# A change to a kernel

A Trainium2 kernel in raw Bass. Each change is traced through the code before it is run; then its result is given, and at the end why.

## The inputs

From the reference program:

~~~python
kernel_name = 'mk_flamingo_gated_d2_seqx_r4_0a4cf0'
~~~

The reference program's inputs, by name, type and shape:

~~~text
x: float32 [2, 1024, 256]
ctx_1024: float32 [2, 77, 256]
mask_BxS2_bf0: bool [2, 77]
g_xattn: float32 [2]
g_ffn: float32 [2]
L0_xattn_Wq: float32 [256, 256]
L0_xattn_bq: float32 [256]
L0_xattn_Wk: float32 [256, 256]
L0_xattn_bk: float32 [256]
L0_xattn_Wv: float32 [256, 256]
L0_xattn_bv: float32 [256]
L0_ffn_w_gate: float32 [768, 256]
L0_ffn_w_up: float32 [768, 256]
L0_ffn_w_down: float32 [256, 768]
L1_xattn_Wq: float32 [256, 256]
L1_xattn_bq: float32 [256]
L1_xattn_Wk: float32 [256, 256]
L1_xattn_bk: float32 [256]
L1_xattn_Wv: float32 [256, 256]
L1_xattn_bv: float32 [256]
L1_xattn_Wo: float32 [256, 256]
L1_xattn_bo: float32 [256]
L1_xattn_logit_scale: float32 [16]
L1_xattn_bias_table: float32 [257, 16]
L1_ffn_w_red: float32 [256, 16]
L1_ffn_wg: float32 [8, 16]
L1_ffn_W1: float32 [8, 256, 512]
L1_ffn_b1: float32 [8, 512]
L1_ffn_W2: float32 [8, 512, 256]
L1_ffn_b2: float32 [8, 256]
~~~

## The kernel

This version passes the check below. Parts that the changes do not touch are left out, as marked.

~~~python
import numpy as np
import concourse.bass as bass
from concourse import mybir
from contextlib import ExitStack
F32 = mybir.dt.float32
BF16 = mybir.dt.bfloat16
I16 = mybir.dt.int16
I32 = mybir.dt.int32
U8 = mybir.dt.uint8
ALU = mybir.AluOpType
ACT = mybir.ActivationFunctionType
AX = mybir.AxisListType
ds = bass.ds
P = 128
NB, S, D = 2, 1024, 256
NT = NB * S // P
TB = S // P
KEYS = 77
CH = D // P
H, HD = 16, 16
HK = H * KEYS
HQ = 4
HQK = HQ * KEYS
NQ = H // HQ
VE = 2 * HD
F = 768
FJ = F // P
BLK = 32
QB = 512
NQB = NB * S // QB
# ... lines 31 to 35 left out
MAXD = 128
NEAR = 2
EXT = NEAR * P + KEYS - 1
# ... lines 39 to 46 left out
NEG = -(2.0 ** 126)
# ... lines 48 to 52 left out
class Signals:
    def __init__(self, sem):
# ... lines 55 to 58 left out
        self.ld_l1 = sem("ld_l1")
        self.ld_ext = sem("ld_ext")
        self.ld_near = sem("ld_near")
# ... lines 62 to 85 left out
        self.ext_sb = sem("ext_sb")
# ... lines 87 to 134 left out
        self.p_done = sem("p_done")
        self.tq_p = sem("tq_p")
        self.no_done = sem("no_done")
# ... lines 138 to 145 left out
        self.near_sb = sem("near_sb")
        self.const_sb = sem("const_sb")
# ... lines 148 to 209 left out
    def link(self, ins):
        self.eng.wait_ge(self.sem, self.mark(ins))
# ... lines 212 to 217 left out
def flamingo_kernel(nc, a, out):
    ctx = ExitStack()
    with ctx:
        def sb(name, shape, dt=F32):
            return ctx.enter_context(nc.sbuf_tensor(name, shape, dt))
# ... lines 223 to 227 left out
        ext_d = nc.dram_tensor("bias_by_distance", [H, EXT], F32).ap()
# ... lines 229 to 231 left out
        BIGU = sb("big_u", [P, FJ * NB * S])
        TMP = sb("tmp", [P, 6144])
        FW = sb("ffn_w", [P, 4608])
        GT = BIGG[:, :].rearrange("p (j n) -> p j n", j=FJ)
        UT_ = BIGU[:, :].rearrange("p (j n) -> p j n", j=FJ)
        def part(reg, off, shape, dt=F32):
            n = int(np.prod(shape[1:]))
            words = n if dt in (F32, I32) else n // 2
            v = reg[0:shape[0], off:off + words]
            if dt != F32:
                v = v.bitcast(dt)
            if len(shape) == 3:
                v = v.rearrange("p (a b) -> p a b", a=shape[1])
            if len(shape) == 4:
                v = v.rearrange("p (a b c) -> p a b c", a=shape[1], b=shape[2])
            return v
        ident = sb("ident", [P, P])
        flipb = sb("flipb", [P, P], BF16)
        ones = sb("ones", [P, P])
        onesb = sb("onesb", [P, P], BF16)
        before = sb("before", [P, P], BF16)
        headof = sb("headof", [P, 8])
        expand = sb("expand", [H, D])
# ... lines 255 to 271 left out
        CTX = part(BIGU, 8192, [KEYS, NB, D])
        WK0 = part(BIGU, 0, [P, CH, D])
        WQ0 = part(BIGU, 512, [P, CH, D])
        WV0 = part(BIGU, 1024, [P, CH, D])
        bq0 = sb("bq0", [P, CH])
        bk0 = sb("bk0", [P, CH])
        bv0 = part(BIGU, 8704, [1, D])
        CTXT = part(BIGU, 8960, [P, CH, NB * KEYS])
        WQ0T = part(BIGU, 1536, [P, CH, D])
        K0T = part(BIGU, 2048, [P, CH, NB * KEYS])
        A0 = sb("a0", [P, CH, NB * KEYS])
        V0 = sb("v0", [KEYS, NB, D])
        s0 = part(BIGU, 3072, [P, 4, KEYS])
        R0 = part(BIGU, 3392, [P, NB * KEYS])
        wqm = part(BIGU, 3552, [P, CH])
        y2a = part(BIGU, 4096, [P, 4, D])
        xTa = part(BIGU, 5120, [P, CH, 4 * P])
        pa = part(BIGU, 6144, [P, 4, KEYS])
        pTa = part(BIGU, 6528, [KEYS, 4, P])
        stat = sb("stat", [P, 4, 6])
        stat0 = part(BIGU, 3568, [P, 4, 6])
# ... lines 293 to 298 left out
        WN = part(TMP, 0, [P, 18 * 8, BLK])
# ... lines 300 to 302 left out
        WNI = part(BIGU, 0, [P, 48, BLK])
# ... lines 304 to 314 left out
        ng = part(TMP, 0, [P, 2, HF], I16)
        sig = TMP[:, :].rearrange("p (a b) -> p a b", a=2)[:, :, HF:2 * HF]
        nz = part(TMP, 0, [P, 2, HF], I16)
        nu = part(TMP, HF, [P, 2, HF], I16)
        y3 = part(TMP, 0, [P, 4, D])
# ... lines 320 to 323 left out
        WO1 = sb("wo1", [P, CH, D])
        bq1 = sb("bq1", [P, CH])
        bk1 = sb("bk1", [P, CH])
        bv1 = part(FW, 1536, [1, D])
        CTXLT = part(FW, 1824, [P, CH, NB * KEYS])
        bo1 = sb("bo1", [P, D])
        ls = sb("ls", [H, 1])
        els = sb("els", [H, 1])
        hscale = sb("hscale", [H, 1])
        cscale = sb("cscale", [P, CH])
        keep8 = sb("keep8", [P, NB * KEYS], U8)
        keep = part(FW, 2388, [P, NB * KEYS])
# ... lines 336 to 342 stand in the diff
        rkeep = sb("rkeep", [P, NB])
# ... lines 344 to 355 stand in the diff
        attT = part(BIGG, 11776, [P, 2, D])
        pT = part(BIGU, 8192, [KEYS, 2, H * P])
        oT = part(TMP, 0, [P, 2, NQ * P])
        rd = sb("rd", [P, 2, H])
        mx = sb("mx", [P, 2, HQ])
        WR = part(FW, 1792, [P, CH, G])
        WRT = part(FW, 2132, [G, D])
        wg = sb("wg", [E, G])
        wg2 = sb("wg2", [E, G])
        wgn = sb("wgn", [E, G])
        wss = sb("wss", [E, 3])
        WGNT = sb("wgnT", [G, E])
        GM = sb("gm", [P, CH, 32])
        W1 = part(BIGG, 0, [P, E * CH, HID])
        W2 = part(BIGU, 0, [P, E * HJ, D])
        B1 = part(FW, 0, [P, E * HID])
        B2 = part(TMP, 0, [P, E * D])
        y4 = part(TMP, 4736, [P, 4, D])
        lT = part(BIGG, 11264, [P, 2, P])
        y4T = part(BIGG, 9216, [P, 8, D])
        LG = part(BIGU, 8192, [P, NT, E])
        LX = part(BIGU, 8320, [P, NT, E])
        LM = sb("lm", [P, NT])
        OH = part(BIGU, 8448, [P, NT, E])
        OHB = sb("onehotb", [P, NT, E], BF16)
        CUM = part(BIGU, 8704, [P, NT, E])
# ... lines 382 to 391 left out
        IN_SLOT = part(BIGU, 8832, [P, NT, NS])
        PLACE = part(BIGU, 9216, [P, NT, KINDS * NS], BF16)
        AT_ROW = part(BIGU, 10240, [P, NT, P], BF16)
        KW = KBD[:, :, :].rearrange("p n k -> p (n k)")
# ... lines 396 to 407 left out
        rb = [part(BIGG, 8192, [P, NP + 1, ROW]), part(BIGU, 8192, [P, NP, ROW])]
# ... lines 409 to 414 left out
        NPB = TB // 2
        FAR = NPB - NEAR // 2
        def position(t):
            return t // TB * TB + (t - NEAR) % TB
        def tile_at(p):
            return p // TB * TB + (p + NEAR) % TB
# ... lines 421 to 423 left out
        def _(sp):
# ... lines 425 to 437 left out
            for n, g in enumerate(("g_xattn", "g_ffn")):
                sp.dma_start(gates[:, 2 * n:2 * n + 2], row(a[g]).to_broadcast([P, 2])).then_inc(s.ld_l0, 16)
            for b in range(NB):
                sp.dma_start(X[:, b * TB:(b + 1) * TB, 0:D],
                             a["x"][b].rearrange("(t p) d -> p t d", p=P)).then_inc((s.ld_x, s.ld_x1)[b], 16)
            for n, w in enumerate(("L0_ffn_w_gate", "L0_ffn_w_up")):
                sp.dma_start(WN[:, n * 48:(n + 1) * 48, :].rearrange("p (j q) k -> p j (q k)", j=FJ),
                             a[w].rearrange("(j p) c -> p j c", p=P)).then_inc(s.ld_ffn, 16)
            sp.dma_start(WN[:, 96:144, :].rearrange("p (j q) k -> p j (q k)", j=CH),
                         a["L0_ffn_w_down"].rearrange("(j p) c -> p j c", p=P)).then_inc(s.ld_ffn, 16)
            sp.dma_start(WQ1[:, :, :], chunks(a["L1_xattn_Wq"])).then_inc(s.ld_l1, 16)
            sp.dma_start(WO1[:, :, :], chunks(a["L1_xattn_Wo"])).then_inc(s.ld_l1, 16)
            sp.dma_start(bq1[:, :], column(a["L1_xattn_bq"]), allow_slow_non_contiguous=True).then_inc(s.ld_l1, 16)
            sp.dma_start(bk1[:, :], column(a["L1_xattn_bk"]), allow_slow_non_contiguous=True).then_inc(s.ld_l1, 16)
            sp.dma_start(bo1[:, :], row(a["L1_xattn_bo"]).to_broadcast([P, D])).then_inc(s.ld_l1, 16)
# ... lines 453 to 459 stand in the diff
            sp.dma_start(tabT, a["L1_xattn_bias_table"].rearrange("r h -> h r"), allow_slow_non_contiguous=True).then_inc(s.ld_ext, 16)
            sp.wait_ge(s.ext_sb, 1)
            sp.dma_start(ext_d, ext).then_inc(s.ext_stored, 16)
            sp.wait_ge(s.gu_ps, 2 * FJ * NQB)
            sp.dma_start(CTXL, a["ctx_1024"].rearrange("b k d -> k b d")).then_inc(s.ld_late, 16)
            sp.dma_start(WK1, chunks(a["L1_xattn_Wk"])).then_inc(s.ld_late, 16)
            sp.dma_start(WV1, chunks(a["L1_xattn_Wv"])).then_inc(s.ld_late, 16)
            sp.dma_start(bv1, row(a["L1_xattn_bv"])).then_inc(s.ld_late, 16)
            sp.dma_start(WR, chunks(a["L1_ffn_w_red"])).then_inc(s.ld_late, 16)
# ... lines 469 to 479 stand in the diff
            sp.dma_start(W2.rearrange("p (e c) h -> p e c h", e=E),
                         a["L1_ffn_W2"].rearrange("e (c p) h -> p e c h", p=P)).then_inc(s.ld_w2, 16)
            sp.wait_ge(s.kbd_sb, 1)
            sp.dma_start(B1, row(a["L1_ffn_b1"].rearrange("e h -> (e h)")).to_broadcast([P, E * HID])).then_inc(s.ld_b1, 16)
            sp.wait_ge(s.x3_done, NT)
            sp.dma_start(B2, row(a["L1_ffn_b2"].rearrange("e h -> (e h)")).to_broadcast([P, E * D])).then_inc(s.ld_b2, 16)
            rows_t = rows_d.rearrange("(t p) c -> p t c", p=P)
            sp.wait_ge(s.ln_row, 1)
            sp.dma_start(rows_t[:, 0:TB, :], X[:, 0:TB, :]).then_inc(s.row_stored0, 16)
            sp.dma_start(rows_t[:, TB + NEAR:NT, :], X[:, TB + NEAR:NT, :]).then_inc(s.row_stored1, 16)
            sp.wait_ge(s.ln_row, 2)
            sp.dma_start(rows_t[:, TB:TB + NEAR, :], X[:, TB:TB + NEAR, :]).then_inc(s.row_stored2, 16)
        @block.gpsimd
        def _(pool):
# ... lines 494 to 498 left out
            pool.tensor_copy(onesb[:, :], ones[:, :])
            c.link(pool.memset(flipb[:, :], 0.0))
            c.link(pool.affine_select(out=flipb[:, :], in_=flipb[:, :], compare_op=ALU.not_equal, fill=1.0,
# ... lines 502 to 515 left out
            c.link(pool.affine_select(out=before[:, :], in_=onesb[:, :], compare_op=ALU.is_gt, fill=0.0,
# ... lines 517 to 531 left out
            def rstds(t, mv_ready, done, per):
                pool.wait_ge(mv_ready, t + 4)
                pool.sem_inc(s.pool_past, 1)
                c.link(pool.tensor_scalar(ve[:, :], mv[:, :, 1], EPS, None, ALU.add))
                pool.tensor_tensor(rstd[:, :], ve[:, :], mhalf[:, 0:4], ALU.pow).then_inc(done, 1)
            def rstds_of(a, b, ready, done, n):
                pool.wait_ge(ready, n)
                c.link(pool.tensor_scalar(ve4[:, a:b], mv4[:, a:b, 1], EPS, None, ALU.add))
                pool.tensor_tensor(rstd4[:, a:b], ve4[:, a:b], mhalf[:, a:b], ALU.pow).then_inc(done, 1)
            def quantised(n, part_):
                b = slice(48 * n, 48 * (n + 1))
                if part_ == 0:
# ... lines 544 to 546 left out
                    pool.tensor_tensor(WNI, WN[:, b, :], wrec[:, b].unsqueeze(2).to_broadcast([P, 48, BLK]),
                                       ALU.mult).then_inc(s.wsteps_sb, 1)
                else:
                    pool.wait_ge(s.wround_sb, n + 1)
                    (pool.tensor_tensor(WN[:, b, :], WNI, wscale[:, b].unsqueeze(2).to_broadcast([P, 48, BLK]),
                                              ALU.mult)).then_inc(s.wq_sb, 1)
            def rstds_a(g):
                rstds_of(4 * g, 4 * g + 4, s.mv_a, s.rstd_a, 4 * g + 4)
            rstds_a(0)
            rstds_a(1)
            for g in range(NT // 4):
                rstds(4 * g, s.mv_b, s.rstd_b, 2)
                if g < 2:
                    rstds_a(g + 2)
                if g == 0:
# ... lines 562 to 583 stand in the diff
            quantised(2, 0)
            quantised(2, 1)
            all_max(MG)
            pool.wait_ge(s.gu_ps, 2 * FJ * NQB)
            pool.tensor_copy(gap, keep8[:, :])
            pool.tensor_scalar(keepv[:, :], keepc8[:, :], -1.0, 1.0, ALU.mult, ALU.add)
            pool.tensor_scalar(keep, keep8[:, :], -1.0, 1.0, ALU.mult, ALU.add).then_inc(s.keep_sb, 1)
            all_max(MZ)
            all_max(MU)
            all_max(MP)
            pool.wait_ge(s.k1_sb, 1)
            K1B = K1T[:, :, :].rearrange("p c (b k) -> p c b k", b=NB)
            for b in range(NB):
                for ci in range(CH):
                    n = (b * CH + ci) * 8
                    last = pool.tensor_tensor(KBD[:, n:n + 8, :],
                                              K1B[:, ci, b, :].unsqueeze(1).to_broadcast([P, 8, KEYS]),
                                              headof[:, :].unsqueeze(2).to_broadcast([P, 8, KEYS]), ALU.mult)
            last.then_inc(s.kbd_sb, 1)
            with pool.Fori(0, NT // 4) as i:
                c.enter(i, 1)
                rstds(4 * i, s.mv_c, s.rstd_c, 1)
            c.leave(NT // 4)
            pool.wait_ge(s.wo_sb, 1)
# ... lines 608 to 621 stand in the diff
            pool.wait_ge(s.coef_sb, 1)
            c.link(pool.tensor_copy(vals[:, :, 2], coef[:, :]))
            c.link(pool.tensor_tensor(rest[:, :], coef[:, :], vals[:, :, 2], ALU.subtract))
            c.link(pool.tensor_copy(vals[:, :, 3], rest[:, :]))
            c.link(pool.tensor_tensor(rest[:, :], rest[:, :], vals[:, :, 3], ALU.subtract))
            pool.tensor_copy(vals[:, :, 4], rest[:, :]).then_inc(s.vals_sb, 1)
            chunk = [n for n, k in enumerate(GATHERS) for _ in range(k)]
            def gather(t):
                pool.indirect_dma_start(rb[t % 2][:, t // 2, :], None, rows_d,
                                        bass.IndirectOffsetOnAxis(gid[:, t:t + 1], 0)).then_inc(s.gathered[chunk[t]], 16)
            def rows_out(t):
                pool.wait_ge(s.res_sb, 2 + t + 1)
                pool.indirect_dma_start(out.rearrange("b s d -> (b s) d"),
                                        bass.IndirectOffsetOnAxis(sid[:, t:t + 1], 0),
# ... lines 636 to 650 left out
        def _(act):
# ... lines 652 to 683 left out
                c.link(act.activation(WNI, WNI, ACT.Copy, bias=MAGIC))
                act.activation(WNI, WNI, ACT.Copy, bias=-MAGIC).then_inc(s.wround_sb, 1)
            xT_out(0)
            weights0(0)
            xT_out(1)
            for g in range(NT // 4):
                weights0T(g)
                if g < NT // 4 - 1:
                    weights0(g + 1)
                if g < NT // 4 - 2:
                    xT_out(g + 2)
                if g == 1:
# ... lines 696 to 702 stand in the diff
            y2T_out(NT // 4 - 1)
            act.sem_inc(s.gu_sb, FJ)
            for q in range(NQB):
                copy(YT[:, :, q * QB:(q + 1) * QB], YT[:, :, q * QB:(q + 1) * QB], s.tq_y, q + 1, s.nq, bias=-MAGIC)
            act.wait_ge(s.pool_consts, 1)
            def gate_out(q, j):
                copy(GT[:, j, q * QB:(q + 1) * QB], pb[j], s.gu_ps, FJ * q + j + 1, s.gu_sb)
            for q in range(NQB):
                if q == 1:
                    rounded(1)
                if q == 2:
                    rounded(2)
                if q == 3:
                    act.activation(warm[:, :], warm[:, :], ACT.Sigmoid)
                for j in range(FJ):
# ... lines 718 to 724 stand in the diff
                c.enter(q, 2)
                for h in range(2):
                    act.wait_ge(s.z_done, 2 * q + h + 1)
                    n3 = ng[:, h, :].rearrange("p (j n) -> p j n", j=3)
                    c.link(act.activation(n3, GT[:, 3 * h:3 * h + 3, ds(q * QB, QB)], ACT.Copy,
                                          scale=sc[:, 13:14]))
                    act.activation(sig[:, h, :], ng[:, h, :], ACT.Sigmoid, scale=sc[:, 12:13]).then_inc(s.sig_done, 1)
                    for j in range(3 * h, 3 * h + 3):
                        copy(UT_[:, j, ds(q * QB, QB)], pb[j], s.gu_ps, FJ * (NQB + q) + j + 1, s.gu_sb)
            c.leave(NQB)
            for g in range(3):
                copy(FW[:, (6 + g) * 512:(7 + g) * 512], pb[g], s.wT_ps, 6 + g + 1, s.wT_sb)
# ... lines 737 to 750 left out
            for b in range(NB):
                copy(V1[:, b * H:(b + 1) * H, 0:HD], pb[5][0:KEYS, b * D:(b + 1) * D].rearrange("p (n d) -> p n d", d=HD),
# ... lines 753 to 755 left out
            def queries(t):
                act.wait_ge(s.q_ps, t + 2)
                for ci in range(CH):
                    ins = act.activation(qT[:, ci, :], pb[4][:, ci * 2 * P:(ci + 1) * 2 * P], ACT.Identity,
                                         bias=bq1[:, ci:ci + 1])
                ins.then_inc(s.q_sb, 2)
            def y3_out(q):
                for u in range(4):
                    o = position(4 * q + u) * P
                    ps = pb[u if q == NQB - 1 else 4 + u]
                    copy(YT[:, :, o:o + P], ps[:, 0:D].rearrange("p (c n) -> p c n", c=CH),
# ... lines 767 to 781 left out
            def pair(t, first=False, last=False):
                for k in range(2 * NQ):
                    if k >= 2:
                        weightsT(t, k - 2)
                    elif not first:
                        weightsT(t - 2, k + 6)
                    if k == 7:
                        heads_out(t, 0)
                        if not last:
                            queries(t + 2)
                    if k == 3 and not first:
                        heads_out(t - 2, 1)
                    e4 = e_[:, k // NQ, (k % NQ) * HQK:(k % NQ + 1) * HQK]
                    act.wait_ge(s.e_sub, NQ * t + k + 1)
                    act.activation(e4, e4, ACT.Exp).then_inc(s.e_exp, 1)
                    if k in (1, 5) and not first:
                        attended(t - 2, k // 4)
            for b in range(NB):
                pair(b * TB, first=b == 0)
                with act.Fori(1, FAR) as i:
                    pair(b * TB + 2 * i)
                pair(b * TB + 2 * FAR, last=b == NB - 1)
# ... lines 804 to 854 left out
        def _(dve):
            c = Chain(dve, s.dve_step)
            def stats(tiles, ready, after=None):
                if after is not None:
                    dve.wait_ge(*after)
                    dve.sem_inc(s.dve_past, 1)
                marks = [c.mark(dve.bn_stats(stat[:, u, :], x)) for u, x in enumerate(tiles)]
                dve.wait_ge(s.dve_step, marks[3])
                dve.sem_inc(s.dve_past, 1)
                for u in range(4):
                    dve.bn_aggr(mv[:, u, :], stat[:, u, :]).then_inc(ready, 1)
            def normalise(u, y, x):
                return dve.tensor_scalar(y, x, mv[:, u, 0:1], rstd[:, u:u + 1], ALU.subtract, ALU.mult)
# ... lines 868 to 879 left out
            def scores0(g):
                b = 4 * g // TB
# ... lines 882 to 885 left out
                for u in range(4):
                    c.mark(dve.scalar_tensor_tensor(s0[:, u, :], pb[2][:, u * KEYS:(u + 1) * KEYS],
                                                    rstd4[:, 4 * g + u:4 * g + u + 1], R0[:, b * KEYS:(b + 1) * KEYS],
                                                    ALU.mult, ALU.add))
# ... lines 890 to 905 left out
            c.link(dve.tensor_reduce(wqm, pb[1].rearrange("p (c n) -> p c n", c=CH), AX.X, ALU.add))
# ... lines 907 to 909 left out
            for ci in range(CH):
                ins = dve.tensor_scalar(K0T[:, ci, :], pb[2][:, ci * NB * KEYS:(ci + 1) * NB * KEYS],
                                        bk0[:, ci:ci + 1], D ** -0.5, ALU.add, ALU.mult)
# ... lines 913 to 917 left out
            for g in range(NT // 4):
# ... lines 919 to 922 left out
                for u in range(4):
                    x = X[:, 4 * g + u, 0:D]
                    dve.wait_ge(s.o0_ps, 4 * g + (2 if u < 2 else 4))
                    dve.scalar_tensor_tensor(x, pb[4 + u // 2][:, u % 2 * D:(u % 2 + 1) * D], rden[:, u:u + 1], x,
                                             ALU.mult, ALU.add).then_inc(s.x1_done, 1)
# ... lines 928 to 934 left out
            def scalar(k, in_, op0, s1, op1=None, s2=None):
                c.link(dve.tensor_scalar(sc[:, k:k + 1], in_, s1, s2, op0, op1 if op1 is not None else ALU.bypass))
            def step_of(k, amax, unit):
                if unit is None:
# ... lines 939 to 952 left out
            for q in range(NQB):
                dve.tensor_scalar(YT[:, :, q * QB:(q + 1) * QB], YT[:, :, q * QB:(q + 1) * QB], sc[:, 11:12], MAGIC,
                                  ALU.mult, ALU.add).then_inc(s.tq_y, 1)
# ... lines 956 to 960 left out
            dve.tensor_reduce(wss[:, 0:1], wg2[:, :], AX.X, ALU.add).then_inc(s.wss_sb, 1)
# ... lines 962 to 975 left out
            dve.sem_inc(s.z_done, 2)
            dve.sem_inc(s.scal_g, 1)
            def half(h):
                return slice(3 * h, 3 * h + 3)
            def rounded(q, h):
                dve.wait_ge(s.sig_done, 2 * q + h + 1)
                return c.mark(dve.tensor_scalar(sig[:, h, :], sig[:, h, :], (U16 - 1) / U16, MAGIC / U16,
                                                ALU.min, ALU.add))
            def gated(q, h, mark):
                dve.wait_ge(s.dve_step, mark)
                dve.scalar_tensor_tensor(GT[:, half(h), ds(q * QB, QB)], sig[:, h, :].rearrange("p (j n) -> p j n", j=3),
                                         MAGIC / U16, ng[:, h, :].rearrange("p (j n) -> p j n", j=3),
                                         ALU.subtract, ALU.mult).then_inc(s.z_done, 1)
# ... lines 989 to 1016 left out
            c.link(dve.tensor_reduce(nkeep[:, :], keep.rearrange("p (b k) -> p b k", b=NB), AX.X, ALU.add))
# ... lines 1018 to 1021 left out
            dve.tensor_copy(V1[:, :, HD].rearrange("k (b h) -> k b h", b=NB),
                            keepv[:, :].unsqueeze(2).to_broadcast([KEYS, NB, H])).then_inc(s.keepv_sb, 1)
            dve.wait_ge(s.ar_sb, MZ)
            dve.sem_inc(s.p_done, 2)
            step_of(14, sc[:, 5:6], sc[:, 12:13])
            dve.sem_inc(s.scal_z, 1)
            dve.wait_ge(s.ar_sb, MU)
            step_of(16, sc[:, 7:8], sc[:, 10:11])
            dve.sem_inc(s.scal_u, 1)
# ... lines 1031 to 1046 left out
            with dve.Fori(0, 2 * NQB) as q:
                b = GT[:, :, ds(q * HB, HB)]
                dve.tensor_scalar(b, b, sc[:, 20:21], MAGIC, ALU.mult, ALU.add).then_inc(s.tq_p, 1)
            dve.wait_ge(s.l1_ps, K1)
            c.link(dve.tensor_copy(cscale[:, :], pb[4][:, 0:CH]))
            for ci in range(CH):
                c.link(dve.tensor_scalar(K1T[:, ci, :], pb[4][:, 2 + ci * NB * KEYS:2 + (ci + 1) * NB * KEYS],
                                         bk1[:, ci:ci + 1], cscale[:, ci:ci + 1], ALU.add, ALU.mult))
            c.link(dve.tensor_tensor(K1T[:, :, :], K1T[:, :, :], keep.unsqueeze(1).to_broadcast([P, CH, NB * KEYS]),
                                     ALU.mult))
            c.link(dve.tensor_reduce(kmean[:, :, :], K1T[:, :, :].rearrange("p c (b k) -> p c b k", b=NB), AX.X, ALU.add))
            c.link(dve.tensor_tensor(kmean[:, :, :], kmean[:, :, :], rkeep[:, :].unsqueeze(1).to_broadcast([P, CH, NB]),
                                     ALU.mult))
            for ci in range(CH):
                c.link(dve.tensor_tensor(fill[:, ci, :].rearrange("p (b k) -> p b k", b=NB),
                                         gap.rearrange("p (b k) -> p b k", b=NB),
                                         kmean[:, ci, :].unsqueeze(2).to_broadcast([P, NB, KEYS]), ALU.mult))
            dve.tensor_tensor(K1T[:, :, :], K1T[:, :, :], fill, ALU.add).then_inc(s.k1_sb, 1)
            scalar(21, sc[:, 19:20], ALU.mult, tg[:, 2:3])
            with dve.Fori(0, NT // 4) as i:
                c.enter(i, 4)
                t = 4 * i
                for u in range(4):
                    dve.wait_ge(s.dn_ps, t + u + 1)
                    dve.scalar_tensor_tensor(rows(t + u), pb[u][:, 0:D], sc[:, 21:22], rows(t + u),
                                             ALU.mult, ALU.add).then_inc(s.x2_done, 1)
# ... lines 1073 to 1078 left out
            def head_out(t, u):
                dve.wait_ge(s.o_ps, t + u + 1)
                o = pb[u][:, 0:H * VE].rearrange("p (h d) -> p h d", d=VE)
                c.link(dve.reciprocal(rd[:, u, :], o[:, :, HD]))
                dve.tensor_tensor(att[:, u, :].rearrange("p (h d) -> p h d", d=HD), o[:, :, 0:HD],
                                  rd[:, u, :].unsqueeze(2).to_broadcast([P, H, HD]), ALU.mult).then_inc(s.att_sb, 1)
            def residual(t, tile, u):
                dve.wait_ge(s.wo_ps, t + u + 1)
                dve.tensor_tensor(rows(tile + u), pb[5][:, 0:D], rows(tile + u), ALU.add).then_inc(s.x3_done, 1)
            def moments(t, tile):
                dve.wait_ge(s.x3_done, t + 2)
                dve.sem_inc(s.dve_past, 1)
                for u in range(2):
                    mk = c.mark(dve.bn_stats(stat[:, u, :], rows(tile + u)))
                dve.wait_ge(s.dve_step, mk)
                dve.sem_inc(s.dve_past, 1)
                for u in range(2):
# ... lines 1096 to 1102 stand in the diff
                        if k in (0, 4):
                            head_out(t - 2, k // 4)
                        if k == 3:
                            dve.wait_ge(s.bo_added, 1)
                        if k in (3, 7):
                            residual(t - 2, before, k // 4)
# ... lines 1109 to 1116 stand in the diff
            per = 2 * NQ + 6
            for b in range(NB):
                pair(b * TB, (b - 1) * TB if b else None)
                with dve.Fori(1, FAR) as i:
# ... lines 1121 to 1127 stand in the diff
            def router_in(a, b):
                for p in range(a, b):
                    t = tile_at(p)
                    dve.wait_ge(s.rstd_d, 1 if p < TB else 2 if p < NT - NEAR else 3)
                    if p >= 4:
                        dve.wait_ge(s.y4T_ps, p - 3)
                    dve.tensor_scalar(y4[:, p % 4, :], X[:, t, 0:D], mv4[:, t, 0:1], rstd4[:, t:t + 1],
                                      ALU.subtract, ALU.mult).then_inc(s.y_d, 1)
            def ln_rows(a, b):
# ... lines 1137 to 1143 stand in the diff
            dve.wait_ge(s.rstd_d, 2)
            ln_rows(0, TB)
            ln_rows(TB + NEAR, NT).then_inc(s.ln_row, 1)
            router_in(4, NT - NEAR)
            dve.wait_ge(s.rstd_d, 3)
            ln_rows(TB, TB + NEAR).then_inc(s.ln_row, 1)
            router_in(NT - NEAR, NT)
            dve.wait_ge(s.lg_ps, NT // 4)
            lg = pb[6][:, 0:NT * 32].rearrange("p (b t e) -> p b t e", b=NB, t=TB)
            LGB = LG.rearrange("p (b t) e -> p b t e", b=NB)
            dve.tensor_copy(LGB[:, :, NEAR:TB, :], lg[:, :, 0:TB - NEAR, 0:E])
            c.link(dve.tensor_copy(LGB[:, :, 0:NEAR, :], lg[:, :, TB - NEAR:TB, 0:E]))
            c.link(dve.tensor_reduce(LM[:, :], LG, AX.X, ALU.max))
            LMB = LM[:, :].unsqueeze(2).to_broadcast([P, NT, E])
            dve.tensor_tensor(LX, LG, LMB, ALU.subtract).then_inc(s.lx_sb, 1)
            c.link(dve.tensor_tensor(OH, LG, LMB, ALU.is_ge))
            c.link(dve.tensor_tensor(OH, OH, rank[:, :].unsqueeze(1).to_broadcast([P, NT, E]), ALU.mult))
# ... lines 1161 to 1164 left out
            c.link(dve.tensor_reduce(LM[:, :], LX, AX.X, ALU.add))
# ... lines 1166 to 1168 left out
            c.link(dve.tensor_reduce(tot[:, :], pb[1][:, 0:NT * E].rearrange("p (t e) -> p e t", e=E), AX.X, ALU.add))
            c.link(dve.tensor_scalar(cnt_i[:, :], tot[:, :], float(P - 1), None, ALU.add))
            c.link(dve.tensor_scalar(cnt_i[:, :], cnt_i[:, :], 7, None, ALU.arith_shift_right))
            c.link(dve.tensor_copy(tiles_e[:, :], cnt_i[:, :]))
            c.link(dve.tensor_tensor(earlier[:, :, :], earlier[:, :, :], tiles_e[:, :].unsqueeze(1).to_broadcast([P, E, E]),
                                     ALU.mult))
            c.link(dve.tensor_reduce(start_e[:, :], earlier[:, :, :], AX.X, ALU.add))
            c.link(dve.tensor_scalar(start128[:, :], start_e[:, :], float(P), None, ALU.mult))
            c.link(dve.tensor_tensor(CUM, pb[0][:, 0:NT * E].rearrange("p (t e) -> p t e", e=E),
                                     start128[:, :].unsqueeze(1).to_broadcast([P, NT, E]), ALU.add))
            c.link(dve.tensor_tensor(CUM, CUM, OH, ALU.mult))
            c.link(dve.tensor_reduce(LM[:, :], CUM, AX.X, ALU.add))
# ... lines 1181 to 1185 left out
            c.link(dve.tensor_tensor(IN_SLOT, nth[:, :].unsqueeze(1).to_broadcast([P, NT, NS]),
                                     quo[:, :].unsqueeze(2).to_broadcast([P, NT, NS]), ALU.is_equal))
            dve.wait_ge(s.vals_sb, 1)
            dve.tensor_tensor(PLACE.rearrange("p t (k n) -> p t k n", k=KINDS),
                              IN_SLOT.unsqueeze(2).to_broadcast([P, NT, KINDS, NS]),
                              vals[:, :, :].unsqueeze(3).to_broadcast([P, NT, KINDS, NS]),
                              ALU.mult).then_inc(s.place_sb, 1)
            for g in range(NT // 4):
                dve.tensor_tensor(AT_ROW[:, 4 * g:4 * g + 4, :], lane[:, :].unsqueeze(1).to_broadcast([P, 4, P]),
                                  rem[:, 4 * g:4 * g + 4].unsqueeze(2).to_broadcast([P, 4, P]),
                                  ALU.is_equal).then_inc(s.at_row_sb, 1)
            c.link(dve.tensor_tensor(slot[:, :, :], slot[:, :, :],
                                     start_e[:, 1:E].unsqueeze(1).to_broadcast([P, NS, E - 1]), ALU.is_ge))
            c.link(dve.tensor_reduce(eslot[:, :], slot[:, :, :], AX.X, ALU.add))
# ... lines 1200 to 1203 left out
            c.link(dve.scalar_tensor_tensor(tok, owner[:, 0, :], float(P), owner[:, 1, :], ALU.mult, ALU.add))
            dve.tensor_scalar(gid, tok, -float(P), 0.0, ALU.add, ALU.max)
            c.link(dve.tensor_scalar(gone, tok, 0.0, float(NOWHERE), ALU.is_equal, ALU.mult))
            dve.scalar_tensor_tensor(sid, tok, -float(P), gone, ALU.add, ALU.add).then_inc(s.owner_sb, 1)
            c.link(dve.tensor_tensor(coef_s, owner[:, 2, :], owner[:, 3, :], ALU.add))
            c.link(dve.tensor_tensor(coef_s, coef_s, owner[:, 4, :], ALU.add))
            dve.wait_ge(s.ld_b1, 16)
            dve.wait_ge(s.ld_b2, 16)
            def bias1(u, i):
                e = dve.value_load(EXPS[0:1, ds(2 * i + u, 1)], min_val=0, max_val=E - 1)
                dve.wait_ge(s.h_ps, 2 * i + u + 1)
                dve.tensor_tensor(hb[:, u, :], pb[2 + u], B1[:, ds(e * HID, HID)], ALU.add).then_inc(s.hb_sb, 1)
# ... lines 1216 to 1218 left out
            def result(u, i, first=False):
# ... lines 1220 to 1224 left out
                c.link(dve.tensor_tensor(ob[:, u, :], pb[6 + u][:, 0:D], B2[:, ds(e * D, D)], ALU.add))
                dve.scalar_tensor_tensor(res[:, u, :], ob[:, u, :], coef_s[:, ds(2 * i + u, 1)], row[:, 0:D],
                                         ALU.mult, ALU.add).then_inc(s.res_sb, 1)
# ... lines 1228 to 1234 left out
            dve.sem_inc(s.res_sb, 2)
# ... lines 1236 to 1248 left out
        def _(pe):
            def mm(out_, lhsT, rhs, first, last):
                return pe.matmul(out_, lhsT=lhsT, rhs=rhs, start=first, stop=last)
# ... lines 1252 to 1263 left out
            def keysT(ps, w, ctx, done):
                for dj in range(CH):
                    for ci in range(CH):
                        ins = mm(ps[:, dj * NB * KEYS:(dj + 1) * NB * KEYS], w[:, ci, dj * P:(dj + 1) * P],
                                 ctx[:, ci, :], ci == 0, ci == CH - 1)
                ins.then_inc(done, 1)
            def values(ps, w, bias, ctx, done):
                for b in range(NB):
                    for ci in range(CH):
                        mm(ps[0:KEYS, b * D:(b + 1) * D], ctx[:, ci, b * KEYS:(b + 1) * KEYS], w[:, ci, :], ci == 0, False)
                    ins = mm(ps[0:KEYS, b * D:(b + 1) * D], ones[0:1, 0:KEYS], bias, False, True)
# ... lines 1275 to 1280 left out
            for ci in range(CH):
                for dj in range(CH):
                    mm(pb[3][:, ci * NB * KEYS:(ci + 1) * NB * KEYS], WQ0T[:, dj, ci * P:(ci + 1) * P], K0T[:, dj, :],
                       dj == 0, dj == CH - 1)
            for dj in range(CH):
                ins = mm(pb[3][:, 320:320 + NB * KEYS], bq0[:, dj:dj + 1].to_broadcast([P, P]), K0T[:, dj, :],
                         dj == 0, dj == CH - 1)
            ins.then_inc(s.a0_ps, 1)
            def transposed(ps, y, done):
                for ci in range(CH):
                    ins = pe.transpose(ps[:, ci * P:(ci + 1) * P], y[:, ci * P:(ci + 1) * P], ident[:, :])
# ... lines 1292 to 1301 left out
            def scores0(g):
                sl = slice(4 * g // TB * KEYS, (4 * g // TB + 1) * KEYS)
# ... lines 1304 to 1306 left out
                for u in range(4):
                    for ci in range(CH):
                        ins = mm(pb[2][:, u * KEYS:(u + 1) * KEYS], xTa[:, ci, u * P:(u + 1) * P], A0[:, ci, sl],
# ... lines 1310 to 1316 left out
            def attended0(g):
# ... lines 1318 to 1320 left out
                for u in range(4):
                    mm(pb[4 + u // 2][:, u % 2 * D:(u % 2 + 1) * D], pTa[:, u, :], V0[:, 4 * g // TB, :],
# ... lines 1323 to 1345 left out
            WF = TMP[:, 0:4608]
# ... lines 1347 to 1349 left out
            def weightsT(w, ps):
                for k in range(4):
                    ins = pe.transpose(ps[:, k * P:(k + 1) * P], WF[:, src[4 * w + k]:src[4 * w + k] + P], ident[:, :])
# ... lines 1353 to 1359 left out
            mm(pb[3][:, 0:P], ones[:, :], diag[:, :], True, True).then_inc(s.ar_sb, 1)
            pe.wait_ge(s.wT_sb, 3)
            pe.wait_ge(s.y2T_sb, CH * NQB)
            for n, w in enumerate((WGT, WUT)):
# ... lines 1364 to 1369 left out
                with pe.Fori(0, NQB) as q:
                    if n == 0:
                        pe.wait_ge(s.nq, q + 1)
                    for j in range(FJ):
                        pe.wait_ge(s.gu_sb, FJ * (n * NQB + q) + j + 1)
                        for ci in range(CH):
                            ins = mm(pb[j], w[:, ci, j * P:(j + 1) * P], YT[:, ci, ds(q * QB, QB)], ci == 0, ci == CH - 1)
                        ins.then_inc(s.gu_ps, 1)
            def layer1_operands():
# ... lines 1379 to 1389 left out
                for ci in range(CH):
                    ins = mm(pb[4][:, ci:ci + 1], expand[:, ci * P:(ci + 1) * P], hscale[:, :], True, True)
# ... lines 1392 to 1402 left out
                for ci in range(CH):
                    ins = mm(pb[7][:, ci * E:(ci + 1) * E], WRT[:, ci * P:(ci + 1) * P], WGNT[:, :], True, True)
# ... lines 1405 to 1407 left out
            def down(q):
                for u in range(4):
# ... lines 1410 to 1413 left out
                    for j in range(FJ):
                        ins = mm(pb[u][:, 0:D], UT_[:, j, t * P:(t + 1) * P], WDT[:, j, :], j == 0, j == FJ - 1)
                    ins.then_inc(s.dn_ps, 1)
            def queries(t):
                for dj in range(CH):
                    for ci in range(CH):
                        ins = mm(pb[4][:, dj * 2 * P:(dj + 1) * 2 * P], WQ1[:, ci, dj * P:(dj + 1) * P],
# ... lines 1421 to 1432 left out
            pe.wait_ge(s.gu_sb, FJ + 2 * FJ * NQB)
            pe.sem_inc(s.y3T_ps, 4)
            for q in range(NQB):
                down(q)
                if q:
                    y3_in(q - 1)
            pe.wait_ge(s.y3T_sb, 4 * NQB - 7)
            queries(0)
            y3_in(NQB - 1)
            def scores(b, k, near):
                u, hq = k // NQ, k % NQ
# ... lines 1444 to 1454 stand in the diff
                pe.wait_ge(s.e_exp, NQ * t + k + 1)
                for h in range(HQ):
                    ins = pe.transpose(pb[6 + k % 2][0:KEYS, h * P:(h + 1) * P],
                                       e_[:, u, hq * HQK + h * KEYS:hq * HQK + (h + 1) * KEYS], ident[:, :])
                ins.then_inc(s.pT_ps, 1)
            def heads(b, t, k):
                u, hq = k // NQ, k % NQ
                pe.wait_ge(s.pT_sb, NQ * t + k + 1)
                for g in range(HQ):
                    h = hq * HQ + g
                    ins = mm(pb[u][g * VE:(g + 1) * VE, hq * P:(hq + 1) * P], V1[:, b * H + h, :],
                             pT[:, u, h * P:(h + 1) * P], True, True)
                if hq == NQ - 1:
                    ins.then_inc(s.oT_ps, 1)
            def tokens_back(t, u):
                pe.wait_ge(s.oT_sb, t + u + 1)
                for hq in range(NQ):
                    ins = pe.transpose(pb[u][:, hq * P:(hq + 1) * P], oT[:, u, hq * P:(hq + 1) * P], ident[:, :])
# ... lines 1473 to 1476 left out
            def project(t, u):
                pe.wait_ge(s.attT_sb, t + u + 1)
                for ci in range(CH):
                    ins = mm(pb[5][:, 0:D], attT[:, u, ci * P:(ci + 1) * P], WO1[:, ci, :], ci == 0, ci == CH - 1)
# ... lines 1481 to 1490 left out
            def pair(b, t, near, before, last=False):
                pe.wait_ge(s.q_sb, t + 2)
                for k in range(2 * NQ):
                    if k >= 2:
                        weightsT(t, k - 2)
                    elif before is not None:
                        weightsT(t - 2, k + 6)
                    scores(b, k, near)
                    if k == 7 and not last:
                        queries(t + 2)
                    if k >= 3:
                        heads(b, t, k - 3)
                    if before is not None:
                        end_of_pair(before, t - 2, k)
                    if k == 7:
# ... lines 1506 to 1518 stand in the diff
                    weightsT(NT - 2, k + 6)
                end_of_pair(NB - 1, NT - 2, k)
            def y4_in(g):
                for p in range(4 * g, 4 * g + 4):
                    if p >= 4:
                        pe.wait_ge(s.y4T_sb, p - 3)
                    pe.wait_ge(s.y_d, p + 1)
                    transposed(pb[p % 4], y4[:, p % 4, :], s.y4T_ps)
            def logits(g):
                if g == 1:
                    pe.wait_ge(s.x3_done, NT)
                if g >= 2:
                    pe.wait_ge(s.lT_sb, g - 1)
                for ci in range(CH):
                    for u in range(4):
                        pe.wait_ge(s.y4T_sb, 4 * g + u + 1)
                        ins = mm(pb[4 + g % 2][32 * u:32 * (u + 1), 0:P], GM[:, ci, :],
# ... lines 1536 to 1550 left out
            mm(pb[1][:, 0:NT * E], onesb[:, :], oh, True, True)
            mm(pb[0][:, 0:NT * E], before[:, :], oh, True, False)
            for t in range(NT - 1):
                n = NT - 1 - t
                ins = mm(pb[0][:, (t + 1) * E:NT * E].rearrange("p (t e) -> p t e", e=E), onesb[:, :],
                         OHB[:, t:t + 1, :].to_broadcast([P, n, E]), False, t == NT - 2)
            ins.then_inc(s.cnt_ps, 1)
            pe.wait_ge(s.place_sb, 1)
            for t in range(NT):
                pe.wait_ge(s.at_row_sb, t // 4 + 1)
                ins = mm(pb[7][:, 0:KINDS * NS], AT_ROW[:, t, :], PLACE[:, t, :], t == 0, t == NT - 1)
# ... lines 1562 to 1570 left out
            def layer1(u, i):
                e = pe.value_load(EXPS[0:1, ds(2 * i + u, 1)], min_val=0, max_val=E - 1)
                pe.wait_ge(s.ysT_sb, 2 * i + u + 1)
                for ci in range(CH):
                    ins = mm(pb[2 + u], ysT[:, u, ci * P:(ci + 1) * P], W1f[:, ds(e * (CH * HID) + ci * HID, HID)],
# ... lines 1576 to 1582 left out
            def layer2(u, i):
# ... lines 1584 to 1586 left out
                for j in range(HJ):
                    ins = mm(pb[6 + u][:, 0:D], hT[:, u, j * P:(j + 1) * P], W2f[:, ds(e * (HJ * D) + j * D, D)],
# ... lines 1589 to 1626 left out
~~~

## The check

Each version is built for the chip and then run in the instruction-level simulator with its race detector on. The run must end, and the outputs must be finite and agree with the reference within bounds. A version can fail by a data race, a semaphore race, a deadlock, NaN or inf, wrong values, a read of memory that it has not written, or a refusal by the build. The simulator fills memory that was never written with NaN and refuses most reads of bytes that still belong to an earlier tile.

## Change 1, to the kernel above

~~~diff
--- before.py
+++ after.py
@@ -336,7 +336,6 @@
         K1T = part(FW, 0, [P, CH, NB * KEYS])
         KBD = sb("k_blockdiag", [P, NB * CH * 8, KEYS])
         V1 = sb("v1", [KEYS, NB * H, VE])
-        mrow8 = sb("mrow8", [1, NB * KEYS], U8)
         keepc8 = sb("keepc8", [KEYS, NB], U8)
         keepv = sb("keepv", [KEYS, NB])
         nkeep = sb("nkeep", [P, NB])
@@ -344,12 +343,10 @@
         kmean = sb("kmean", [P, CH, NB])
         gap = part(FW, 2542, [P, NB * KEYS])
         fill = part(FW, 2696, [P, CH, NB * KEYS])
-        mrow = part(BIGU, 10720, [1, NB * KEYS])
-        MROW = sb("mask_row", [1, NB, HK], BF16)
+        mneg = sb("mask_neg", [P, NB * KEYS])
         tabT = part(BIGU, 7168, [H, 2 * MAXD + 1])
         ext = part(BIGU, 7680, [H, EXT])
-        BN = part(TMP, 1024, [P, NEAR * 3, HK], BF16)
-        bstage = part(TMP, 4736, [P, HK])
+        BN = part(TMP, 1024, [P, NB, NEAR * HK])
         e_ = part(BIGG, 8192, [P, 2, HK])
         qT = part(BIGG, 10752, [P, CH, 2 * P])
         att = part(BIGG, 11264, [P, 2, D])
@@ -453,7 +450,6 @@
             sp.dma_start(ls[:, :], a["L1_xattn_logit_scale"].rearrange("(h a) -> h a", a=1)).then_inc(s.ld_l1, 16)
             mask = a["mask_BxS2_bf0"].rearrange("b k -> (b k)").rearrange("(a n) -> a n", a=1)
             sp.dma_start(keep8[:, :], mask.to_broadcast([P, NB * KEYS])).then_inc(s.ld_l1, 16)
-            sp.dma_start(mrow8[:, :], mask).then_inc(s.ld_l1, 16)
             sp.dma_start(wg[:, :], a["L1_ffn_wg"]).then_inc(s.ld_l1, 16)
             sp.dma_start(keepc8[:, :], a["mask_BxS2_bf0"].rearrange("b k -> k b"),
                          allow_slow_non_contiguous=True).then_inc(s.ld_l1, 16)
@@ -469,11 +465,8 @@
             sp.wait_ge(s.ext_stored, 16)
             sp.wait_ge(s.p_done, 2 + 2 * NQB)
             for n in range(NEAR):
-                if n:
-                    sp.wait_ge(s.near_sb, n)
-                sp.dma_start(bstage.rearrange("p (h k) -> p h k", h=H),
-                             bass.AP(tensor=ext_d.tensor, offset=EXT - KEYS - n * P - (P - 1),
-                                     ap=[[1, P], [EXT, H], [1, KEYS]])).then_inc(s.ld_near, 16)
+                sp.dma_start(BN[:, NB - 1, n * HK:(n + 1) * HK].rearrange("p (h k) -> p h k", h=H),
+                             bass.AP(tensor=ext_d.tensor, offset=n * P, ap=[[1, P], [EXT, H], [1, KEYS]])).then_inc(s.ld_near, 16)
             sp.wait_ge(s.dn_ps, NT)
             sp.dma_start(W1.rearrange("p (e c) h -> p e c h", e=E),
                          a["L1_ffn_W1"].rearrange("e (c p) h -> p e c h", p=P)).then_inc(s.ld_w1, 16)
@@ -562,22 +555,19 @@
                     quantised(0, 0)
                 if g == 1:
                     quantised(0, 1)
-            pool.wait_ge(s.ld_l1, 16 * 10)
+            pool.wait_ge(s.ld_l1, 16 * 9)
             def all_max(n):
                 pool.wait_ge(s.am_sb, n)
                 k = 2 * (n - 1)
                 pool.partition_all_reduce(sc[:, k + 1:k + 2], sc[:, k:k + 1], P,
                                           bass.bass_isa.ReduceOp.max).then_inc(s.ar_sb, 1)
             quantised(1, 0)
-            c.link(pool.tensor_scalar(mrow, mrow8[:, :], NEG, None, ALU.mult))
-            mrow3 = mrow.rearrange("p (b k) -> p b k", b=NB)
-            for b in range(NB):
-                ins = pool.tensor_copy(MROW[:, b, :].rearrange("p (h k) -> p h k", h=H),
-                                       mrow3[:, b, :].unsqueeze(1).to_broadcast([1, H, KEYS]))
-            ins.then_inc(s.const_sb, 1)
+            pool.tensor_scalar(mneg[:, :].rearrange("p (b k) -> p b k", b=NB),
+                               keep8[:, :].rearrange("p (b k) -> p b k", b=NB)[:, :, ::-1], NEG, None,
+                               ALU.mult).then_inc(s.const_sb, 1)
             pool.wait_ge(s.ld_ext, 16)
-            c.link(pool.tensor_copy(ext[:, 0:MAXD - 1], tabT[:, 0:1].to_broadcast([H, MAXD - 1])))
-            pool.tensor_copy(ext[:, MAXD - 1:EXT], tabT[:, 0:EXT - MAXD + 1]).then_inc(s.ext_sb, 1)
+            c.link(pool.tensor_copy(ext[:, EXT - MAXD + 1:EXT], tabT[:, 0:1].to_broadcast([H, MAXD - 1])))
+            pool.tensor_copy(ext[:, 0:EXT - MAXD + 1], tabT[:, 0:EXT - MAXD + 1][:, ::-1]).then_inc(s.ext_sb, 1)
             pool.wait_ge(s.wss_sb, 1)
             pool.tensor_tensor(wss[:, 1:2], wss[:, 0:1], half[:, :], ALU.pow).then_inc(s.wnorm_sb, 1)
             quantised(1, 1)
@@ -608,14 +598,14 @@
             pool.wait_ge(s.y_c, NT)
             pool.tensor_tensor(X[:, :, 0:D], X[:, :, 0:D], bo1[:, :].unsqueeze(1).to_broadcast([P, NT, D]),
                                ALU.add).then_inc(s.bo_added, 1)
-            for n in range(NEAR):
-                pool.wait_ge(s.ld_near, 16 * (n + 1))
-                for k in range(3):
-                    ins = pool.tensor_copy(BN[:, 3 * n + k, :], bstage)
-                    if k < 2:
-                        c.link(ins)
-                        c.link(pool.tensor_tensor(bstage, bstage, BN[:, 3 * n + k, :], ALU.subtract))
-                ins.then_inc(s.near_sb, 1)
+            pool.wait_ge(s.const_sb, 1)
+            pool.wait_ge(s.ld_near, 16 * NEAR)
+            for b in range(NB):
+                c.link(pool.tensor_tensor(BN[:, b, :].rearrange("p (h k) -> p h k", h=NEAR * H),
+                                          BN[:, NB - 1, :].rearrange("p (h k) -> p h k", h=NEAR * H),
+                                          mneg[:, b * KEYS:(b + 1) * KEYS].unsqueeze(1).to_broadcast([P, NEAR * H, KEYS]),
+                                          ALU.add))
+            pool.sem_inc(s.near_sb, 1)
             rstds_of(0, TB, s.mv_d, s.rstd_d, TB)
             rstds_of(TB + NEAR, NT, s.mv_d, s.rstd_d, NT - NEAR)
             rstds_of(TB, TB + NEAR, s.mv_d, s.rstd_d, NT)
@@ -696,7 +686,7 @@
                     rounded(0)
                 if g:
                     y2T_out(g - 1)
-            act.wait_ge(s.ld_l1, 16 * 10)
+            act.wait_ge(s.ld_l1, 16 * 9)
             act.activation(els[:, :], ls[:, :], ACT.Exp).then_inc(s.els_sb, 1)
             for g in range(3):
                 copy(FW[:, (3 + g) * 512:(4 + g) * 512], pb[g], s.wT_ps, g + 1, s.wT_sb)
@@ -718,7 +708,6 @@
                     gate_out(q, j)
             for g in range(3):
                 copy(FW[:, g * 512:(g + 1) * 512], pb[(6, 7, 0)[g]], s.wT_ps, 3 + g + 1, s.wT_sb)
-            act.wait_ge(s.const_sb, 1)
             act.wait_ge(s.ext_stored, 16)
             act.wait_ge(s.scal_g, 1)
             with act.Fori(0, NQB) as q:
@@ -1096,7 +1085,7 @@
                     mk = c.mark(dve.bn_aggr(mv[:, u, :], stat[:, u, :]))
                 dve.wait_ge(s.dve_step, mk)
                 dve.tensor_copy(mv4[:, ds(tile, 2), :], mv[:, 0:2, :]).then_inc(s.mv_d, 2)
-            def pair(t, before):
+            def pair(t, before, near=None):
                 for k in range(2 * NQ):
                     u, hq = k // NQ, k % NQ
                     if before is not None:
@@ -1109,8 +1098,14 @@
                     s4 = pb[2 + k % 2][:, 0:HQK].rearrange("p (h k) -> p h k", h=HQ)
                     m4 = mx[:, k % 2, :]
                     dve.wait_ge(s.s_ps, NQ * t + k + 1)
+                    e4 = e_[:, u, hq * HQK:(hq + 1) * HQK].rearrange("p (h k) -> p h k", h=HQ)
+                    if near is not None:
+                        o = u * HK + hq * HQK
+                        c.link(dve.tensor_tensor(e4, s4, BN[:, near, o:o + HQK].rearrange("p (h k) -> p h k", h=HQ)[:, :, ::-1],
+                                                 ALU.add))
+                        s4 = e4
                     c.link(dve.tensor_reduce(m4, s4, AX.X, ALU.max))
-                    dve.tensor_tensor(e_[:, u, hq * HQK:(hq + 1) * HQK].rearrange("p (h k) -> p h k", h=HQ), s4,
+                    dve.tensor_tensor(e4, s4,
                                       m4.unsqueeze(2).to_broadcast([P, HQ, KEYS]), ALU.subtract).then_inc(s.e_sub, 1)
                 if before is not None:
                     moments(t - 2, before)
@@ -1121,7 +1116,8 @@
                     c.enter(i - 1, per)
                     pair(b * TB + 2 * i, b * TB + NEAR + 2 * i - 2)
                 c.leave(FAR - 1)
-                pair(b * TB + 2 * FAR, b * TB + TB - 2)
+                dve.wait_ge(s.near_sb, 1)
+                pair(b * TB + 2 * FAR, b * TB + TB - 2, b)
             head_out(NT - 2, 0)
             residual(NT - 2, (NB - 1) * TB, 0)
             head_out(NT - 2, 1)
@@ -1137,7 +1133,6 @@
                 dve.tensor_copy(X[:, a:b, RSTD], rstd4[:, a:b])
                 return dve.scalar_tensor_tensor(X[:, a:b, NMR], mv4[:, a:b, 0], -1.0, rstd4[:, a:b],
                                                 ALU.mult, ALU.mult)
-            dve.wait_ge(s.near_sb, NEAR)
             router_in(0, 4)
             residual(NT - 2, (NB - 1) * TB, 1)
             moments(NT - 2, (NB - 1) * TB)
@@ -1444,11 +1439,7 @@
                 ps = pb[2 + k % 2][:, 0:HQK]
                 cols = slice(hq * HQK, (hq + 1) * HQK)
                 ci, n = hq // 2, (b * CH + hq // 2) * 8 + (hq % 2) * HQ
-                ins = mm(ps, qT[:, ci, u * P:(u + 1) * P], KBD[:, n:n + HQ, :].rearrange("p h k -> p (h k)"), True, not near)
-                if near:
-                    for m in range(3):
-                        mm(ps, flipb[:, :], BN[:, 3 * u + m, cols], False, False)
-                    ins = mm(ps, onesb[0:1, :], MROW[0:1, b, cols], False, True)
+                ins = mm(ps, qT[:, ci, u * P:(u + 1) * P], KBD[:, n:n + HQ, :].rearrange("p h k -> p (h k)"), True, True)
                 ins.then_inc(s.s_ps, 1)
             def weightsT(t, k):
                 u, hq = k // NQ, k % NQ
@@ -1506,13 +1497,11 @@
                         tokens_back(t, 0)
             pe.wait_ge(s.kbd_sb, 1)
             pe.wait_ge(s.wo_sb, 1)
-            pe.wait_ge(s.const_sb, 1)
             pe.wait_ge(s.y3T_sb, NT)
             for b in range(NB):
                 pair(b, b * TB, False, b - 1 if b else None)
                 with pe.Fori(1, FAR) as i:
                     pair(b, b * TB + 2 * i, False, b)
-                pe.wait_ge(s.near_sb, NEAR)
                 pair(b, b * TB + 2 * FAR, True, b, b == NB - 1)
             for k in range(7):
                 if k < 2:
~~~

### Trace

1. Hunks in order.
 - `mrow8`, `mrow` and `MROW` go. `mneg` [P,154] F32 arrives. `BN` becomes F32 [P,NB,NEAR*HK] at TMP word 1024, and `bstage` goes.
 - SP: the `mrow8` load goes (`ld_l1`). The near loads now land in `BN[:, NB - 1]` at DRAM offset `n * P`, without the `near_sb` wait.
 - Pool: `ld_l1` waits for 9 loads. `mneg` is built reversed, `ext` is written reversed, and two in-place adds with one `near_sb` increment replace the three-way split.
 - ACT: 9 loads, and the `const_sb` wait goes.
 - DVE: `pair` gets `near`, an add into `e4`, and a wait on `near_sb` 1. The wait before `router_in(0, 4)` goes.
 - PE: the bias and mask matmuls go, with the `const_sb` and `near_sb` waits.

2. `ld_l1` count. The printed loads left are WQ1, WO1, bq1, bk1, bo1, ls, keep8, wg and keepc8, which is nine. Both printed waits say `16 * 9`. A wait for ten on a left-out line would hang, but none is printed.

3. Space. `mneg` adds 616 bytes per partition. `MROW` alone freed 2*1232*2 = 4928. The total falls.

4. Does `BN` fit TMP? Its size is 2*2464 = 4928 words, so it covers 1024..5952 of 6144. Half b=0 is 1024..3488 and half b=1 is 3488..5952. `oT` and `y3` end at 1024. `y4` covers 4736..5760 and so lies inside half b=1, as it lay inside `bstage` before.

5. Does the early DMA overwrite live bytes? The load now writes 3488..5952 after `sp.wait_ge(s.p_done, 2 + 2 * NQB)`. The old load wrote only 4736..5968.
 - The gate pass holds `ng` at 0..1536 and `sig` at 1536..3072 and 4608..6144. `gated` finishes before the products that `p_done` counts.
 - Words 3072..4608 hold the down weights, `WN[:, 96:144]`, which PE transposes for `wT_ps` 7 to 9. ACT copies those with `copy(FW[:, (6 + g) * 512:...` directly after the gate loop.
 - `nz` and `nu` are two-slot int16 buffers of the later product pass, and `dve.sem_inc(s.p_done, 2)` primes their producer. The producing lines (737 to 750 or thereabouts) and the DVE product loop are left out. The printed copies precede that part of ACT's stream, so a `p_done` of 10 that depends on ACT's `nz`/`nu` also follows PE's reads. Nothing printed contradicts this; the residual doubt is the left-out lines.

6. Is the table direction right? `EXT` = 332. The old row was ext[i] = tab[0] for i < 127, else tab[i-127]. The new row has `ext[:, 0:205]` = tab[204-j] and the last 127 entries tab[0]; this equals old ext[331-j].
 - Old bias after `flipb`, for lane p: the start is 332-77-128n-127, plus (127-p)+k, giving old ext[255-128n-p+k].
 - New stored value: new ext[128n+p+j], read reversed with j = 76-k, giving old ext[331-128n-p-76+k] = old ext[255-128n-p+k]. These are equal.
 - Largest index: 128+127+76 = 331, which is the last entry. The DRAM read is in bounds.
 - The flip is a flip of keys only, so lanes need no crossing.

7. Is the mask direction right? `mneg[b, j]` = keep8[b, 76-j]*NEG. Added to `BN` in stored order and read through `[:, :, ::-1]`, it lands on key k. `keep8` is 1 at a masked key, since `keepv` = 1 - `keepc8`, matching the old `mrow8` use. Values are -2^126 or -0, finite. A row with every key masked gives equal values and zero after the max subtraction.

8. Pool adds. `pool.wait_ge(s.ld_near, 16 * NEAR)` is 32, the full total of both DMAs; the Trainium skill's DMA page makes only the full count proof of landing, and both loads are covered by it. For b=0, `BN[:, 0]` is written from raw `BN[:, 1]`. The link waits for it. For b=1 the add is in place and elementwise at the same addresses. That is linked too, then `pool.sem_inc(s.near_sb, 1)` follows a completed add. So the sequencer increment is not early. `mneg` is fenced by `const_sb`, on its own producing instruction. Shapes agree: [P,32,77], with 32 = NEAR*H.

9. Old readers of half b=0 (1024..3488): `nz` and `nu` bytes are finished at `p_done` 10, which SP waited for before the load that `ld_near` reports.

10. Near pair on DVE. Per k: wait `s_ps`, add PSUM and `BN` into `e4`, link, reduce `e4`, link, subtract in place, `e_sub`. The add has one PSUM input and one SBUF input; the Vector limit is one tensor from PSUM, so it is legal. Dense float reversed by step -1 is an ordinary free-axis step. Each same-engine read-after-write has its link, as the Vector page demands.
 - Is `e4` still read by PE for pair t-2? is answered by order on PE: PE issues `weightsT(t-2, k)` well before `scores` of the same k in the next pair; the matmul bearing `s_ps` follows those transposes in order, and matmuls complete in program order.
 - PSUM bank 2+k%2: its read now ends with the add, before `e_sub`. Release is no earlier than before.
 - First trip k=0: o = 0. Middle k=5: u=1, hq=1, o = 1232+308 = 1540, a slice to 1848. Last k=7: o = 1232+924 = 2156, to 2464, exact.

11. Chain counts. `per = 2 * NQ + 6` serves only the loop pairs, where `near` is None and links per k are unchanged. The extra links are in unrolled pairs after `c.leave`, so the count continues from them into the next b.

12. Deadlock? DVE waits `near_sb` 1 before each near pair; Pool's add needs `y_c` NT, which precedes attention, plus `ld_near` and `const_sb`. The first DVE pairs already needed `bo_added`, earlier on the same Pool stream. No dependency runs back to DVE's near pair. SP no longer waits on `near_sb`.

13. Removed waits. ACT's `const_sb` guarded `mrow` in BIGU, now gone; `ext` and `tabT` there remain guarded by `ext_stored`, which follows `ext_sb`. PE no longer reads `MROW`, `flipb` or `BN` in `scores`; `onesb` and `before` were made at the start of Pool's stream, ahead of `kbd_sb`. With `first=True, last=True` each score is a complete group.
 - DVE's removed wait before `router_in` guarded `y4` over `bstage`. DVE itself reads `BN` last, with links, before writing `y4`. B2 is loaded after `x3_done` NT, also later than those reads. Closed.

14. Weighing. The index algebra agrees and every new read has its fence. The riskiest new access is the DMA into TMP 3488..4608, closed by `sp.wait_ge(s.p_done, 2 + 2 * NQB)` as far as the printed lines reach; next is builder acceptance of the reversed slices. The forecast is a pass.

Verdict before the run: it passes the check (chance of passing: 82 in 100).

### Result

The version passed the check. It also gave the right result on a Trainium2 chip.

## Why change 1 passed

A near version failed with a data race:

~~~text
RaceCondition: Single-core race (core 0)
WRITE(big_u) without proper synchronization with prior op WRITE(big_u) that updates ld_near to 16, but this WRITE only waited on ld_near >= 0. The prior op is SDMA packets on HWDGE queue of SP (qSPDynamicHW) engines 0,1,2,3,4,5,6,7,8,9,10,11,12,13,14,15 (#30 on engine 0).
Prior Instruction I-86 :  SP DMACopy wait:S[p_done]>=10 out=[dt.float32@big_u_set+3072:[[12288, 128], [77, 16], [1, 77]]] in=[dt.float32@bias_by_distance_set:[[1, 128], [332, 16], [1, 77]]] queue=qSPDynamicHW mode=Copy oob_is_err=True cce_op=AluOpType.bypass single_packet=False ant_dge_precooked=True  update:S[ld_near]+=16
[cut]
~~~

From that version to this one (the hunks that bear on the fault; 2 others are left out):

~~~diff
--- before.py
+++ after.py
@@ -348,5 +348,4 @@
         ext = part(BIGU, 7680, [H, EXT])
         BN = part(TMP, 1024, [P, NB, NEAR * HK])
-        BR = part(BIGU, 3072, [P, NEAR * HK])
         e_ = part(BIGG, 8192, [P, 2, HK])
         qT = part(BIGG, 10752, [P, CH, 2 * P])
@@ -467,7 +466,6 @@
             sp.wait_ge(s.p_done, 2 + 2 * NQB)
             for n in range(NEAR):
-                sp.dma_start(BR[:, n * HK:(n + 1) * HK].rearrange("p (h k) -> p h k", h=H),
-                             bass.AP(tensor=ext_d.tensor, offset=n * P,
-                                     ap=[[1, P], [EXT, H], [1, KEYS]])).then_inc(s.ld_near, 16)
+                sp.dma_start(BN[:, NB - 1, n * HK:(n + 1) * HK].rearrange("p (h k) -> p h k", h=H),
+                             bass.AP(tensor=ext_d.tensor, offset=n * P, ap=[[1, P], [EXT, H], [1, KEYS]])).then_inc(s.ld_near, 16)
             sp.wait_ge(s.dn_ps, NT)
             sp.dma_start(W1.rearrange("p (e c) h -> p e c h", e=E),
@@ -603,5 +603,5 @@
             for b in range(NB):
                 c.link(pool.tensor_tensor(BN[:, b, :].rearrange("p (h k) -> p h k", h=NEAR * H),
-                                          BR.rearrange("p (h k) -> p h k", h=NEAR * H)[:, :, ::-1],
+                                          BN[:, NB - 1, :].rearrange("p (h k) -> p h k", h=NEAR * H),
                                           mneg[:, b * KEYS:(b + 1) * KEYS].unsqueeze(1).to_broadcast([P, NEAR * H, KEYS]),
                                           ALU.add))
~~~

The easiest place to break was where the near bias lands after `sp.wait_ge(s.p_done, 2 + 2 * NQB)`, that is 10. The near version put it in `BR`, words 3072..5536 of BIGU. I-86 is its n=0 load: offset 3072, carrying the wait `p_done` >= 10. The message shows what was missing: a later write of the same bytes must be ordered after the load, as by a wait for `ld_near`, itself or through a chain of waits, and this one had waited for 0.

The later writer is cut from the message. BIGU is still in use after `p_done`: `down` reads `UT_`, and `W2`, at word 0 of BIGU, is loaded after `sp.wait_ge(s.dn_ps, NT)` with no `ld_near` wait. The message names the other party only as a write of `big_u`; which one is not printed.

The passing version loads `BN[:, NB - 1]`, TMP words 3488..5952. The printed later writers there are ordered. Pool waits for `16 * NEAR` before its adds. DVE waits for `near_sb` before reading `BN` and writes `y4` after those reads. `B2` starts at TMP word 0 and ends by word 2048 (the 128 words from `LG` to `LX` allow at most 8 for `E`), so it meets only half b=0 of `BN`; it waits for `x3_done` NT, which also follows the reads. The near version had a reversal in Pool's read of `BR`; the passing version has it in DVE's read `[:, :, ::-1]`, with `mneg` reversed to match.

The trace in hindsight. Steps 5, 8 and 13 decided it: TMP is free at `p_done` 10, the full `ld_near` count is waited for, and `y4` and `B2` come after the last `BN` read. Step 12 is false where it says "The first DVE pairs already needed `bo_added`": that wait stands under `before is not None`, and `pair(0, None)` skips it; the loop pairs are the first to need it. The conclusion survives, because Pool's adds still depend on nothing from the near pair. Step 1 is false where it says "two in-place adds": the b=0 add reads `BN[:, NB - 1]` and writes `BN[:, 0]`, and only the b=1 add is in place, as step 8 has it. Step 5 rested on left-out lines for the `nz`/`nu` order and for which words PE transposes; the clean run settles the race for the simulator. Step 14's doubt over reversed slices is settled: the build accepted them, and the chip run gave the right result.

To carry over. When a DMA target moves into a shared region, list every later writer of those words and check that each has a chain of waits back to the DMA's full count; the wait before the load covers only the earlier users.
